# A change to a kernel

A Trainium2 kernel in raw Bass. Each change is traced through the code before it is run; then its result is given, and at the end why.

## The inputs

From the reference program:

~~~python
kernel_name = 'mk_adj_ffn_d1_adj_r2_e4d03a'
~~~

The reference program's inputs, by name, type and shape:

~~~text
x: float32 [16, 512, 256]
adj: float32 [16, 512, 512]
L0_gnn_W1: float32 [512, 256]
L0_gnn_b1: float32 [512]
L0_gnn_gamma: float32 [512]
L0_gnn_beta: float32 [512]
L0_gnn_W2: float32 [256, 512]
L0_gnn_b2: float32 [256]
L0_ffn_weight: float32 [256, 256]
~~~

## The kernel

This version passes the check below. Parts that the changes do not touch are left out, as marked.

~~~python
import concourse.bass as bass
from concourse import mybir
from concourse.alu_op_type import AluOpType as ALU
from contextlib import ExitStack
def adjacency_gnn_then_fp8_ffn(nc, x, adj, W1, b1, gamma, beta, W2, b2, ffn_w, out):
    FP32, FP16, BF16, U32 = mybir.dt.float32, mybir.dt.float16, mybir.dt.bfloat16, mybir.dt.uint32
    ACT = mybir.ActivationFunctionType
    AX = mybir.AxisListType
    ALL_REDUCE_MAX = bass.bass_isa.ReduceOp.max
    PART = 128
    G, C, D = x.shape
    F = W1.shape[0]
    TILES = C // PART
    DT = D // PART
    FT = F // PART
    assert (TILES, DT, FT) == (4, 2, 4) and G % 2 == 0 and G >= 6 and W2.shape == (D, F) and ffn_w.shape == (D, D)
    PAIRS = TILES // 2
    EPS = 1e-5
    FP8_MAX = 448.0
    AMAX_FLOOR = 1e-12
    SMALLEST = 1.2e-38
    M_SCALE = 64.0
    Z_DOWN = 1.0 / 16.0
    Z_SCALE = M_SCALE * Z_DOWN
    W_SCALE = 256.0
    X_DOWN = 1.0 / 16.0
    X_SCALE = W_SCALE * X_DOWN
    EXPONENT = 0x7F800000
    WEIGHT_FLOOR = 1e-30
    ROUND_FLOOR = 1.5 * 2.0 ** -6
    ROUND_SCALE = float(2 ** 20 - 1)
    W_PAD = 4
    U_STRIDE = D + 2
# ... lines 34 to 37 left out
    with ExitStack() as ctx:
        def sb(name, shape, dt):
            return ctx.enter_context(nc.sbuf_tensor(name, shape, dt))
        rows = sb("rows", [PART, 240], FP32)
        taken = [0]
        def small(*shape):
            size = 1
            for s in shape:
                size *= s
            at, taken[0] = taken[0], taken[0] + size
            part = rows[:, at:at + size]
            return part if len(shape) == 1 else part.rearrange("p (a b) -> p a b", b=shape[1])
        def sem(name):
            return ctx.enter_context(nc.semaphore(name))
        x1 = sb("x1", [PART, G, TILES, D], FP32)
        v = sb("v", [PART, G, TILES, D], FP32)
        w1_hi = sb("w1_hi", [PART, DT, F], FP16)
        w1_lo = sb("w1_lo", [PART, DT, F], FP16)
        w2_hi = sb("w2_hi", [PART, FT, D], FP16)
        w2_lo = sb("w2_lo", [PART, FT, D], FP16)
        wq = sb("wq", [PART, DT, D], BF16)
        b1_all = sb("b1_all", [PART, F], FP32)
        b2_all = sb("b2_all", [PART, D], FP32)
        gamma_col = sb("gamma_col", [PART, FT], FP32)
        beta_col = sb("beta_col", [PART, FT], FP32)
        ident = sb("ident", [PART, PART], FP32)
        ident16 = sb("ident16", [PART, PART], FP16)
        ident_bf = sb("ident_bf", [PART, PART], BF16)
        bias_row = sb("bias_row", [PART, PAIRS, D], FP16)
        bias_lhs = sb("bias_lhs", [PART, PART], FP16)
        edge_w = sb("edge_w", [PART, TILES, G, W_PAD], BF16)
        edge_w_now = sb("edge_w_now", [PART, TILES, W_PAD], BF16)
        adj_in = sb("adj_in", [PART, TILES, C], FP32)
        H = [sb(f"H{p}", [PART, TILES, C], FP16) for p in range(2)]
        HT = [sb(f"HT{p}", [PART, TILES, C], FP16) for p in range(2)]
# ... lines 73 to 123 left out
        dinv_mul = small(2)
        bias_mul = small(1)
        bias_col = small(DT)
        ffn_scale = small(8)
        setup = v[:, G - 8:G, :, :].rearrange("p g k d -> p (g k d)")
        w1_raw = setup[:, 0:1024].rearrange("p (k d) -> p k d", k=FT)
        w2_raw = setup[:, 1024:2048].rearrange("p (k f) -> p k f", k=DT)
        w1T_raw = setup[:, 2048:3072].rearrange("p (k f) -> p k f", k=DT)
        w2T_raw = setup[:, 3072:4096].rearrange("p (k d) -> p k d", k=FT)
        w2g_raw = setup[:, 4096:5120].rearrange("p (k d) -> p k d", k=FT)
        edge_rows = setup[:, 5120:5632]
        edge_cols = setup[:, 5632:5696].rearrange("p (k g) -> p k g", k=TILES)
        edge_rest = setup[:, 5696:5760].rearrange("p (k g) -> p k g", k=TILES)
        edge_rest2 = setup[:, 5760:5824].rearrange("p (k g) -> p k g", k=TILES)
        bias_f = setup[:, 6144:6400]
        bias_lo_f = setup[:, 6400:6528].bitcast(FP16)
        bias_hi_f = setup[:, 6528:6656].bitcast(FP16)
        ffn_raw = setup[:, 7168:7680]
        wq_in, wq_rounder, wq_sum = adj_in[:, 0, :], adj_in[:, 1, :], adj_in[:, 2, :]
        q_abs = [h[:, 2 * p:2 * p + 2, :].rearrange("p a b -> p (a b)") for p in range(2)]
        q_sum = [adj_in[:, 2 * p:2 * p + 2, :].rearrange("p a b -> p (a b)") for p in range(2)]
        q_rounder = [H[p][:, :, :].rearrange("p a b -> p (a b)").bitcast(FP32) for p in range(2)]
        q_nat = [HT[p][:, 0:2, :].rearrange("p a b -> p (a b)").bitcast(BF16) for p in range(2)]
        qT = [HT[p][:, 2:4, :].bitcast(BF16) for p in range(2)]
        bank = [ctx.enter_context(nc.psum_tensor(f"bank{i}", [PART, 512], FP32)) for i in range(8)]
        def p_bank(j, at):
            return bank[7] if (j, at) == (3, 1) else bank[j % 3]
        p2_banks = [bank[1], bank[2], bank[0], bank[1]]
        o_banks = [bank[2], bank[0], bank[1], bank[2]]
        t_banks = [bank[3], bank[4], bank[5], bank[3]]
        z_banks = [bank[4], bank[5]]
        x_banks = [bank[3], bank[4]]
        a_banks = [bank[5], bank[3], bank[4], bank[5]]
        ht_banks = [bank[6], bank[7]]
        d_bank = bank[6]
        y_banks = [[bank[0], bank[1]], [bank[2], bank[3]]]
        qT_banks = [bank[6], bank[7]]
        x_in, adj_fetched = sem("x_in"), sem("adj_fetched")
        w1_in, w2_in, ffn_in, edge_in, vec_in = sem("w1_in"), sem("w2_in"), sem("ffn_in"), sem("edge_in"), sem("vec_in")
# ... lines 163 to 167 left out
        w2g_done, bias_col_psum, bias_col_done, bias_out = sem("w2g_done"), sem("bias_col_psum"), sem("bias_col_done"), sem("bias_out")
        w1_hi_done, w2_hi_done, weights_done, edge_w_done, bias_done = (
            sem("w1_hi_done"), sem("w2_hi_done"), sem("weights_done"), sem("edge_w_done"), sem("bias_done"))
        x_six_done, v_six_done, deg_steps, dinv1_done, dinv2_done = (
            sem("x_six_done"), sem("v_six_done"), sem("deg_steps"), sem("dinv1_done"), sem("dinv2_done"))
        x_moments, x_rstd_done, x_var_done, u_done, u_hi_done, u_lo_done, base_half, base_done = (
            sem("x_moments"), sem("x_rstd_done"), sem("x_var_done"), sem("u_done"), sem("u_hi_done"),
            sem("u_lo_done"), sem("base_half"), sem("base_done"))
        H_done, HT_psum, HT_done, edge_w_copied = sem("H_done"), sem("HT_psum"), sem("HT_done"), sem("edge_w_copied")
        p_psum, binv_done, m_hi_done, m_lo_done = sem("p_psum"), sem("binv_done"), sem("m_hi_done"), sem("m_lo_done")
        z_psum, z_hi_done, z_lo_done = sem("z_psum"), sem("z_hi_done"), sem("z_lo_done")
        d_psum, dve_chain = sem("d_psum"), sem("dve_chain")
        a_psum, a_done, relu_done, mean_done, sq_done = sem("a_psum"), sem("a_done"), sem("relu_done"), sem("mean_done"), sem("sq_done")
        h_var_done, h_rstd_done, h_shift_done = sem("h_var_done"), sem("h_rstd_done"), sem("h_shift_done")
        h_done, h_done_pool = sem("h_done"), sem("h_done_pool")
        hT_psum, hT_hi_done, hT_lo_done = sem("hT_psum"), sem("hT_hi_done"), sem("hT_lo_done")
        xw_psum, xw_hi_done, xw_lo_done = sem("xw_psum"), sem("xw_hi_done"), sem("xw_lo_done")
        p2_psum, m2_hi_done, m2_lo_done = sem("p2_psum"), sem("m2_hi_done"), sem("m2_lo_done")
        o_psum, x1_done, v_moments = sem("o_psum"), sem("x1_done"), sem("v_moments")
        v_var_done, v_shift_done, v_rstd_done, v_done, v_amax_done = (
            sem("v_var_done"), sem("v_shift_done"), sem("v_rstd_done"), sem("v_done"), sem("v_amax_done"))
        row_amax_done, all_amax_done, ffn_scales_done = sem("row_amax_done"), sem("all_amax_done"), sem("ffn_scales_done")
        q_abs_done, q_rounder_done, q_sum_done, q_done = sem("q_abs_done"), sem("q_rounder_done"), sem("q_sum_done"), sem("q_done")
        qT_psum, qT_done, y_psum, y_done, out_stored = sem("qT_psum"), sem("qT_done"), sem("y_psum"), sem("y_done"), sem("out_stored")
        block = ctx.enter_context(nc.Block())
        def wait(eng, semaphore, count):
            if isinstance(count, int) and count <= 0:
                return
            eng.wait_ge(semaphore, count)
        def run_steps(eng, step):
            for n in range(3):
                step(n, n % 2, n)
            with eng.Fori(3, G - 2, 2) as n:
                step(n, 1, None)
                step(n + 1, 0, None)
            for n in range(G - 1, G + 2):
                step(n, n % 2, n)
        def run_ffn_steps(eng, step):
            for n in range(2):
                step(n, n % 2, n)
            with eng.Fori(2, G - 3, 2) as n:
                step(n, 0, None)
                step(n + 1, 1, None)
            for n in range(G - 2, G + 2):
                step(n, n % 2, n)
        def first_order(at):
            if at == 1:
                return ((True, (0, 1, 2, 3)), (False, (0, 1, 2, 3)))
            return ((True, (0, 1, 2)), (False, (0, 1, 2)), (True, (3,)), (False, (3,)))
        def live(at, g_ahead):
            return at is None or 0 <= at + g_ahead < G
        @block.sync
        def _(sp):
            def fetch_x(g):
                wait(sp, x_in, 16 * g)
                sp.dma_start(x1[:, bass.ds(g, 1), :, :], x_dram[bass.ds(g, 1)].rearrange("g p k d -> p g k d")).then_inc(x_in, 16)
            def fetch_adj(g):
                wait(sp, H_done, g)
                sp.dma_start(adj_in[:, :, :], adj_dram[bass.ds(g, 1)].rearrange("g p k e -> p (g k) e")).then_inc(adj_fetched, 16)
            fetch_x(0)
# ... lines 228 to 230 left out
            sp.dma_start(w2_raw, W2.rearrange("(k p) f -> p k f", p=PART)).then_inc(w2_in, 16)
            sp.dma_start(ffn_raw.rearrange("p (k d) -> p k d", k=DT), ffn_w.rearrange("(k p) d -> p k d", p=PART)).then_inc(ffn_in, 16)
            with sp.Fori(1, G - 1) as g:
                fetch_adj(g)
# ... lines 235 to 241 left out
        def _(pool):
# ... lines 243 to 252 left out
            def x_inverse_std(g):
                pool.wait_ge(x_moments, g + 1)
                nc.gpsimd.tensor_tensor(x_var[:, :], x_mv[:, :, 1], eps_col[:, :], ALU.add).then_inc(x_var_done, 1)
                pool.wait_ge(x_var_done, g + 1)
                nc.gpsimd.tensor_tensor(x_rstd[:, :], x_var[:, :], minus_half[:, :], ALU.pow).then_inc(x_rstd_done, 1)
            def u_low(g):
                pool.wait_ge(u_hi_done, g + 1)
                wait(pool, p_psum, TILES * g)
                nc.gpsimd.tensor_tensor(u_lo[:, :, :], u[:, :, :], u_hi[:, :, 0:D], ALU.subtract).then_inc(u_lo_done, 1)
            def make_base(g):
                nc.gpsimd.tensor_tensor(u[:, :, :], u[:, :, :], b2_all[:, :].unsqueeze(1).to_broadcast([PART, TILES, D]), ALU.add).then_inc(base_half, 1)
                pool.wait_ge(base_half, g + 1)
                nc.gpsimd.tensor_tensor(pool_gate[:, :], eps_col[:, :], eps_col[:, :], ALU.add)
                base = x1[:, bass.ds(g, 1), :, :].rearrange("p g k d -> p (g k) d")
                nc.gpsimd.tensor_tensor(base, base, u[:, :, :], ALU.add).then_inc(base_done, 1)
            def fetch_edge_w(g):
                wait(pool, d_psum, g)
                nc.gpsimd.tensor_copy(edge_w_now[:, :, :], edge_w[:, :, bass.ds(g, 1), :].rearrange("p k g c -> p (k g) c")).then_inc(edge_w_copied, 1)
            def normalise_h(g):
# ... lines 272 to 283 left out
            def v_inverse_std(g):
                pool.wait_ge(v_moments, g + 1)
                nc.gpsimd.tensor_tensor(v_var[:, :], v_mv[:, :, 1], eps_col[:, :], ALU.add).then_inc(v_var_done, 1)
                nc.gpsimd.tensor_scalar(v_neg_mean[:, :], v_mv[:, :, 0], -1.0, 0.0, ALU.mult, ALU.add).then_inc(v_var_done, 1)
                pool.wait_ge(v_var_done, 2 * (g + 1))
                nc.gpsimd.tensor_tensor(v_rstd[:, :], v_var[:, :], minus_half[:, :], ALU.pow).then_inc(v_rstd_done, 1)
                pool.wait_ge(v_rstd_done, g + 1)
                nc.gpsimd.tensor_tensor(v_shift[:, :], v_neg_mean[:, :], v_rstd[:, :], ALU.mult).then_inc(v_shift_done, 1)
# ... lines 292 to 302 left out
            def step(n, par, at):
                if live(at, 1):
                    x_inverse_std(n + 1)
                    u_low(n + 1)
                    if at != 0:
                        make_base(n + 1)
                    fetch_edge_w(n + 1)
                if at == 0:
                    pool.wait_ge(amax_rows, 4)
                    nc.gpsimd.partition_all_reduce(w_amax_all[:, 1:4], w_amax[:, 1:4], PART, ALL_REDUCE_MAX).then_inc(amax_all, 1)
                if live(at, 0):
                    normalise_h(n)
                if at == 0:
                    make_base(1)
                if live(at, -1):
                    v_inverse_std(n - 1)
            run_steps(pool, step)
            pool.wait_ge(row_amax_done, 1)
            nc.gpsimd.partition_all_reduce(ffn_scale[:, 1:2], ffn_scale[:, 0:1], PART, ALL_REDUCE_MAX).then_inc(all_amax_done, 1)
            def ffn_step(n, par, at):
                if live(at, 0):
                    pool.wait_ge(q_sum_done, n + 1)
                    wait(pool, qT_psum, n - 1)
                    nc.gpsimd.tensor_tensor(q_nat[par], q_sum[par], q_rounder[par], ALU.subtract).then_inc(q_done, 1)
            run_ffn_steps(pool, ffn_step)
        @block.scalar
        def _(act):
            act.wait_ge(edge_rows_zero, 1)
            act.dma_start(edge_rows[0:G, :], edge_w_dram).then_inc(edge_in, 16)
            act.dma_start(b1_all[:, :], b1.partition_broadcast(PART)).then_inc(vec_in, 16)
# ... lines 333 to 336 left out
            def u_high(g):
                act.wait_ge(u_done, TILES * (g + 1))
                wait(act, p_psum, TILES * g)
                nc.scalar.activation(u_hi[:, :, 0:D], u[:, :, :], ACT.Copy).then_inc(u_hi_done, 1)
            u_high(0)
            for k in range(DT):
                act.wait_ge(w1_T, k + 1)
                nc.scalar.activation(w1T_raw[:, k, :], bank[3 + k][:, :], ACT.Copy).then_inc(w1T_copied, 1)
            def step(n, par, at):
                for is_m, tiles in first_order(at):
                    for j in tiles:
                        if at == 0 and j == 3 and is_m:
                            act.wait_ge(scales_done, 1)
                            for k in range(DT):
                                nc.scalar.activation(w1_hi[:, k, :], w1T_raw[:, k, :], ACT.Copy, scale=w_mul[:, 0:1]).then_inc(w1_hi_done, 1)
                        if is_m and live(at, 0):
                            act.wait_ge(binv_done, TILES * n + j + 1)
                            nc.scalar.activation(m_hi[:, j, :], p_bank(j, at)[:, 0:D], ACT.Copy, scale=binv64[:, j:j + 1]).then_inc(m_hi_done, 1)
                        if not is_m and live(at, -1):
                            act.wait_ge(hT_psum, TILES * (n - 1) + j + 1)
                            nc.scalar.activation(hT_hi[:, j, :], t_banks[j][:, :], ACT.Copy).then_inc(hT_hi_done, 1)
                if live(at, 0):
                    for k in range(DT):
                        act.wait_ge(z_psum, DT * n + k + 1)
                        nc.scalar.activation(z_hi[:, k, :], z_banks[k][:, :], ACT.Copy, scale=Z_DOWN).then_inc(z_hi_done, 1)
                if at == 0:
                    for q in range(PAIRS):
                        act.wait_ge(w2_T, q + 1)
                        nc.scalar.activation(w2T_raw[:, 2 * q:2 * q + 2, :].rearrange("p k d -> p (k d)"), bank[1 + q][:, :], ACT.Copy).then_inc(w2T_copied, 1)
                if live(at, -2):
                    act.wait_ge(v_shift_done, n - 1)
                    for t in range(TILES):
                        nc.scalar.activation(v[:, bass.ds(n - 2, 1), t, :].rearrange("p g d -> p (g d)"), x1[:, bass.ds(n - 2, 1), t, :].rearrange("p g d -> p (g d)"), ACT.Identity,
                                             bias=v_shift[:, t:t + 1], scale=v_rstd[:, t:t + 1]).then_inc(v_done, 1)
                if live(at, -1):
                    act.wait_ge(xw_psum, PAIRS * (n - 1) + 1)
                    nc.scalar.activation(xw_hi[:, 0:2, :].rearrange("p a d -> p (a d)"), x_banks[0][:, :], ACT.Copy, scale=X_DOWN).then_inc(xw_hi_done, 1)
                if live(at, 1) and at != 0:
                    u_high(n + 1)
                if live(at, -1):
                    act.wait_ge(xw_psum, PAIRS * (n - 1) + 2)
                    nc.scalar.activation(xw_hi[:, 2:4, :].rearrange("p a d -> p (a d)"), x_banks[1][:, :], ACT.Copy, scale=X_DOWN).then_inc(xw_hi_done, 1)
                if live(at, 0):
                    for t in range(TILES):
                        if at == 0 and t == 2:
                            u_high(1)
                        act.wait_ge(a_done, TILES * n + t + 1)
                        nc.scalar.activation(h[:, t, :], h[:, t, :], ACT.Relu, accum_out=h_sum[:, t:t + 1]).then_inc(relu_done, 1)
                for is_m, t in ((True, 0), (True, 1), (False, 0), (True, 2), (False, 1), (True, 3), (False, 2), (False, 3)):
                    if (is_m, t) == (False, 0) and live(at, 0):
                        act.wait_ge(mean_done, n + 1)
                    if is_m and live(at, -1):
                        act.wait_ge(p2_psum, TILES * (n - 1) + t + 1)
                        nc.scalar.activation(m_hi[:, t, :], p2_banks[t][:, 0:D], ACT.Copy, scale=binv[1 - par][:, t:t + 1]).then_inc(m2_hi_done, 1)
                    if not is_m and live(at, 0):
                        nc.scalar.activation(squares[t], h[:, t, :], ACT.Square, bias=h_neg_mean[:, t:t + 1],
                                             accum_out=h_sq[:, t:t + 1]).then_inc(sq_done, 1)
                if at == 0:
                    act.wait_ge(scales_done, 2)
                    nc.scalar.activation(w2_hi[:, :, :], w2g_raw, ACT.Copy, scale=w_mul[:, 1:2]).then_inc(w2_hi_done, 1)
                if live(at, 0):
                    act.wait_ge(h_shift_done, n + 1)
                    for t in range(2):
                        nc.scalar.activation(h[:, t, :], h[:, t, :], ACT.Identity,
                                             bias=h_shift[:, t:t + 1], scale=h_rstd[:, t:t + 1]).then_inc(h_done, 1)
            run_steps(act, step)
            act.wait_ge(ffn_scales_done, 1)
            def magnitude(g, par, first):
                if not first:
                    act.wait_ge(q_rounder_done, g - 1)
                nc.scalar.activation(q_abs[par], v[:, bass.ds(g, 1), :, :].rearrange("p g k d -> p (g k d)"), ACT.Abs,
                                     scale=ffn_scale[:, 4:5]).then_inc(q_abs_done, 1)
            magnitude(0, 0, True)
            magnitude(1, 1, True)
            def ffn_step(n, par, at):
                if live(at, 2):
                    magnitude(n + 2, par, False)
                if live(at, 0):
                    act.wait_ge(qT_psum, n + 1)
                    wait(act, y_psum, PAIRS * (n - 1))
                    nc.scalar.activation(qT[par], qT_banks[par][:, :].bitcast(BF16).rearrange("p (k c) -> p k c", k=DT),
                                         ACT.Copy).then_inc(qT_done, 1)
            run_ffn_steps(act, ffn_step)
        @block.vector
        def _(dve):
            chain = [0]
            def link(ins, k=1):
                chain[0] += k
                ins.then_inc(setup_vec, 1)
                dve.wait_ge(setup_vec, chain[0])
# ... lines 427 to 432 left out
            def x_statistics(g):
                dve.wait_ge(x_in, 16 * (g + 1))
                nc.vector.memset(dve_gate[:, 0:1], 0.0)
                for t in range(TILES):
                    nc.vector.bn_stats(x_six[:, t, :], x1[:, bass.ds(g, 1), t, :].rearrange("p g d -> p (g d)")).then_inc(x_six_done, 1)
                dve.wait_ge(x_six_done, TILES * (g + 1))
                nc.vector.memset(dve_gate[:, 1:2], 0.0)
                for t in range(TILES):
                    ins = nc.vector.bn_aggr(x_mv[:, t, :], x_six[:, t, :])
                ins.then_inc(x_moments, 1)
            def make_u(g):
                dve.wait_ge(x_rstd_done, g + 1)
                wait(dve, base_done, g)
                for t in range(TILES):
                    nc.vector.tensor_scalar(u[:, t, :], x1[:, bass.ds(g, 1), t, :].rearrange("p g d -> p (g d)"),
                                            x_mv[:, t, 0:1], x_rstd[:, t:t + 1], ALU.subtract, ALU.mult).then_inc(u_done, 1)
            def make_mask(g, par):
                dve.wait_ge(adj_fetched, 16 * (g + 1))
                nc.vector.tensor_scalar(H[par][:, :, :], adj_in[:, :, :], 0.0, None, ALU.not_equal).then_inc(H_done, 1)
            x_statistics(0)
            make_u(0)
# ... lines 454 to 466 left out
            def scale_w1():
                dve.wait_ge(amax_all, 1)
                link(nc.vector.tensor_scalar(w_safe[:, 0:1], w_amax_all[:, 0:1], WEIGHT_FLOOR, None, ALU.max))
                link(nc.vector.tensor_scalar(w_pow2[:, 0:1].bitcast(U32), w_safe[:, 0:1].bitcast(U32), EXPONENT, None, ALU.bitwise_and))
                link(nc.vector.reciprocal(w_inv[:, 0:1], w_pow2[:, 0:1]))
                nc.vector.tensor_scalar(w_mul[:, 0:1], w_inv[:, 0:1], W_SCALE, None, ALU.mult).then_inc(scales_done, 1)
                link(nc.vector.tensor_scalar(dinv_mul[:, 0:1], w_pow2[:, 0:1], 1.0 / (Z_SCALE * W_SCALE), None, ALU.mult))
            def magnitudes():
                dve.wait_ge(ffn_in, 16)
                nc.vector.tensor_reduce(w_amax[:, 3:4], ffn_raw, AX.X, ALU.max, apply_absolute_value=True).then_inc(amax_rows, 1)
                dve.wait_ge(w2g_done, 1)
                nc.vector.tensor_reduce(w_amax[:, 1:2], w2g_raw, AX.XY, ALU.max, apply_absolute_value=True).then_inc(amax_rows, 1)
                dve.wait_ge(bias_col_done, 1)
                link(nc.vector.tensor_reduce(w_amax[:, 2:3], bias_col[:, :], AX.X, ALU.max, apply_absolute_value=True))
                nc.vector.tensor_scalar(w_amax[:, 2:3], w_amax[:, 2:3], 1.0 / F, None, ALU.mult).then_inc(amax_rows, 1)
            def scale_w2():
                dve.wait_ge(amax_all, 2)
                link(nc.vector.tensor_tensor(w_safe[:, 1:2], w_amax_all[:, 1:2], w_amax_all[:, 2:3], ALU.max))
                link(nc.vector.tensor_scalar(w_safe[:, 1:2], w_safe[:, 1:2], WEIGHT_FLOOR, None, ALU.max))
                link(nc.vector.tensor_scalar(w_pow2[:, 1:2].bitcast(U32), w_safe[:, 1:2].bitcast(U32), EXPONENT, None, ALU.bitwise_and))
                link(nc.vector.reciprocal(w_inv[:, 1:2], w_pow2[:, 1:2]))
                nc.vector.tensor_scalar(w_mul[:, 1:2], w_inv[:, 1:2], W_SCALE, None, ALU.mult).then_inc(scales_done, 1)
                nc.vector.tensor_scalar(bias_mul[:, :], w_inv[:, 1:2], X_SCALE, None, ALU.mult)
                link(nc.vector.tensor_scalar(dinv_mul[:, 1:2], w_pow2[:, 1:2], 1.0 / X_SCALE, None, ALU.mult))
                nc.vector.tensor_scalar(dinv2[0][:, :], dinv[:, :], dinv_mul[:, 1:2], None, ALU.mult).then_inc(dinv2_done, 1)
            def finish_w2():
                dve.wait_ge(w2_hi_done, 1)
                nc.vector.scalar_tensor_tensor(w2_lo[:, :, :], w2g_raw, w_mul[:, 1:2], w2_hi[:, :, :],
                                               ALU.mult, ALU.subtract).then_inc(weights_done, 1)
                dve.wait_ge(bias_T, 1)
                nc.vector.tensor_scalar(bias_f, bank[3][:, D:2 * D], bias_mul[:, :], None, ALU.mult).then_inc(bias_out, 1)
                dve.wait_ge(bias_out, 1)
                link(nc.vector.tensor_copy(bias_hi_f, bias_f))
                link(nc.vector.tensor_tensor(bias_lo_f, bias_f, bias_hi_f, ALU.subtract))
                for q in range(PAIRS):
                    nc.vector.tensor_copy(bias_row[0:1, q, :], bias_hi_f[0:1, :]).then_inc(bias_done, 1)
                    nc.vector.tensor_copy(bias_row[32:33, q, :], bias_lo_f[32:33, :]).then_inc(bias_done, 1)
            def round_ffn_weight():
                link(nc.vector.tensor_scalar(w_safe[:, 3:4], w_amax_all[:, 3:4], AMAX_FLOOR, None, ALU.max))
                link(nc.vector.reciprocal(w_inv[:, 3:4], w_safe[:, 3:4]))
                link(nc.vector.tensor_scalar(w_mul[:, 3:4], w_inv[:, 3:4], FP8_MAX, None, ALU.mult))
                link(nc.vector.reciprocal(ffn_scale[:, 6:7], w_mul[:, 3:4]))
                link(nc.vector.tensor_scalar(wq_in, ffn_raw, w_mul[:, 3:4], None, ALU.mult))
                link(nc.vector.scalar_tensor_tensor(wq_rounder, wq_in, -1.0, wq_in, ALU.mult, ALU.max))
                link(nc.vector.tensor_scalar(wq_rounder, wq_rounder, ROUND_FLOOR, ROUND_SCALE, ALU.max, ALU.mult))
                link(nc.vector.tensor_tensor(wq_sum, wq_in, wq_rounder, ALU.add))
                link(nc.vector.tensor_tensor(wq[:, :, :].rearrange("p k d -> p (k d)"), wq_sum, wq_rounder, ALU.subtract))
            def step(n, par, at):
                def maskT_out(j):
                    dve.wait_ge(HT_psum, 2 * n + j + 1)
                    nc.vector.tensor_copy(HT[par][:, 2 * j:2 * j + 2, :].rearrange("p a c -> p (a c)"),
                                          ht_banks[j][:, :].bitcast(FP16)).then_inc(HT_done, 1)
                def m_low(j):
                    dve.wait_ge(m_hi_done, TILES * n + j + 1)
                    nc.vector.scalar_tensor_tensor(m_lo[:, j, :], p_bank(j, at)[:, 0:D], binv64[:, j:j + 1], m_hi[:, j, :],
                                                   ALU.mult, ALU.subtract).then_inc(m_lo_done, 1)
                def h_low(t):
                    dve.wait_ge(hT_hi_done, TILES * (n - 1) + t + 1)
                    nc.vector.tensor_tensor(hT_lo[:, t, :], t_banks[t][:, :], hT_hi[:, t, :], ALU.subtract).then_inc(hT_lo_done, 1)
                def invert_count(j):
                    dve.wait_ge(p_psum, TILES * n + j + 1)
                    nc.vector.tensor_scalar(count64[:, j:j + 1], p_bank(j, at)[:, D:D + 1], 1.0, 1.0 / M_SCALE, ALU.max, ALU.mult).then_inc(dve_chain, 1)
                    dve.wait_ge(dve_chain, 5 * n + j + 1)
                    nc.vector.reciprocal(binv64[:, j:j + 1], count64[:, j:j + 1]).then_inc(binv_done, 1)
                m_before_h = ((maskT_out, 0), (invert_count, 0), (invert_count, 1), (m_low, 0), (invert_count, 2), (m_low, 1), (m_low, 2))
                h_before_m = ((h_low, 0), (h_low, 1))
                m_last = ((invert_count, 3), (maskT_out, 1), (m_low, 3))
                h_last = ((h_low, 2), (h_low, 3))
                order = m_before_h + h_before_m + m_last + h_last
                if at == 1:
                    order = ((maskT_out, 0), (maskT_out, 1), *((work, j) for work in (invert_count, m_low, h_low) for j in range(TILES)))
                for work, j in order:
                    if at == 1 and (work, j) == (h_low, 0):
                        finish_w2()
                    if live(at, -1 if work is h_low else 0):
                        work(j)
                    if at == 0 and (work, j) == (maskT_out, 0):
                        scale_w1()
                if at == G:
                    round_ffn_weight()
                if live(at, 0):
                    dve.wait_ge(binv_done, TILES * (n + 1))
                    nc.vector.tensor_scalar(binv[par][:, :], binv64[:, :], 1.0 / M_SCALE, None, ALU.mult).then_inc(dve_chain, 1)
                if live(at, -2):
                    nc.vector.bn_stats(v_six[:, TILES - 1, :], x1[:, bass.ds(n - 2, 1), TILES - 1, :].rearrange("p g d -> p (g d)")).then_inc(v_six_done, 1)
                    dve.wait_ge(v_six_done, TILES * (n - 1))
                    nc.vector.memset(dve_gate[:, 2:3], 0.0)
                    for t in range(TILES):
                        ins = nc.vector.bn_aggr(v_mv[:, t, :], v_six[:, t, :])
                    ins.then_inc(v_moments, 1)
                if live(at, 1) and at != 0:
                    x_statistics(n + 1)
                if at == 0:
                    for k in range(DT):
                        dve.wait_ge(w1_hi_done, k + 1)
                        nc.vector.scalar_tensor_tensor(w1_lo[:, k, :], w1T_raw[:, k, :], w_mul[:, 0:1], w1_hi[:, k, :],
                                                       ALU.mult, ALU.subtract).then_inc(weights_done, 1)
                if live(at, 0):
                    for k in range(DT):
                        dve.wait_ge(z_hi_done, DT * n + k + 1)
                        nc.vector.scalar_tensor_tensor(z_lo[:, k, :], z_banks[k][:, :], Z_DOWN, z_hi[:, k, :],
                                                       ALU.mult, ALU.subtract).then_inc(z_lo_done, 1)
                if live(at, 1) and at != 0:
                    make_u(n + 1)
                if live(at, 0):
                    dve.wait_ge(d_psum, n + 1)
                    nc.vector.tensor_reduce(deg[:, :], d_bank[:, 0:TILES * W_PAD].rearrange("p (k c) -> p k c", c=W_PAD), AX.X, ALU.add).then_inc(deg_steps, 1)
                    dve.wait_ge(deg_steps, 4 * n + 1)
                    nc.vector.tensor_scalar(deg_pos[:, :], deg[:, :], 0.0, None, ALU.is_gt)
                    nc.vector.tensor_scalar(deg_safe[:, :], deg[:, :], SMALLEST, None, ALU.max).then_inc(deg_steps, 1)
                    dve.wait_ge(deg_steps, 4 * n + 2)
                    nc.vector.reciprocal(deg_inv[:, :], deg_safe[:, :]).then_inc(deg_steps, 1)
                    dve.wait_ge(deg_steps, 4 * n + 3)
                    nc.vector.tensor_tensor(dinv[:, :], deg_inv[:, :], deg_pos[:, :], ALU.mult).then_inc(deg_steps, 1)
                    dve.wait_ge(deg_steps, 4 * n + 4)
                    nc.vector.tensor_scalar(dinv1[:, :], dinv[:, :], dinv_mul[:, 0:1], None, ALU.mult).then_inc(dinv1_done, 1)
                    if at != 0:
                        nc.vector.tensor_scalar(dinv2[par][:, :], dinv[:, :], dinv_mul[:, 1:2], None, ALU.mult).then_inc(dinv2_done, 1)
                for q in range(PAIRS):
                    if q == 1 and live(at, -2):
                        dve.wait_ge(v_done, TILES * (n - 1))
                        nc.vector.tensor_reduce(v_amax[:, bass.ds(n - 2, 1)], v[:, bass.ds(n - 2, 1), :, :].rearrange("p g k d -> p (g k) d"), AX.XY, ALU.max, apply_absolute_value=True).then_inc(v_amax_done, 1)
                    if live(at, -1):
                        dve.wait_ge(xw_hi_done, PAIRS * (n - 1) + q + 1)
                        nc.vector.scalar_tensor_tensor(xw_lo[:, 2 * q:2 * q + 2, :].rearrange("p a d -> p (a d)"), x_banks[q][:, :], X_DOWN,
                                                       xw_hi[:, 2 * q:2 * q + 2, :].rearrange("p a d -> p (a d)"),
                                                       ALU.mult, ALU.subtract).then_inc(xw_lo_done, 1)
                if at == 0:
                    x_statistics(1)
                if live(at, 0):
# ... lines 597 to 607 left out
                    dve.wait_ge(relu_done, TILES * (n + 1))
                    nc.vector.tensor_scalar(h_neg_mean[:, :], h_sum[:, :], -1.0 / F, None, ALU.mult).then_inc(mean_done, 1)
                if at == 0:
                    dve.wait_ge(bias_col_psum, 1)
                    nc.vector.tensor_copy(bias_col[:, :], bank[3][:, 0:DT]).then_inc(bias_col_done, 1)
                if live(at, -1):
                    for t in range(TILES):
                        dve.wait_ge(m2_hi_done, TILES * (n - 1) + t + 1)
                        nc.vector.scalar_tensor_tensor(m_lo[:, t, :], p2_banks[t][:, 0:D], binv[1 - par][:, t:t + 1], m_hi[:, t, :],
                                                       ALU.mult, ALU.subtract).then_inc(m2_lo_done, 1)
                if live(at, 1) and at != 0:
                    make_mask(n + 1, 1 - par)
# ... lines 620 to 639 left out
            dve.wait_ge(all_amax_done, 1)
            link(nc.vector.tensor_scalar(ffn_scale[:, 2:3], ffn_scale[:, 1:2], AMAX_FLOOR, None, ALU.max))
            link(nc.vector.reciprocal(ffn_scale[:, 3:4], ffn_scale[:, 2:3]))
            link(nc.vector.tensor_scalar(ffn_scale[:, 4:5], ffn_scale[:, 3:4], FP8_MAX, None, ALU.mult))
            nc.vector.reciprocal(ffn_scale[:, 5:6], ffn_scale[:, 4:5]).then_inc(ffn_scales_done, 1)
            dve.wait_ge(ffn_scales_done, 1)
            link(nc.vector.tensor_tensor(ffn_scale[:, 7:8], ffn_scale[:, 5:6], ffn_scale[:, 6:7], ALU.mult))
            def rounder(g, par):
                dve.wait_ge(q_abs_done, g + 1)
                nc.vector.tensor_scalar(q_rounder[par], q_abs[par], ROUND_FLOOR, ROUND_SCALE, ALU.max, ALU.mult).then_inc(q_rounder_done, 1)
            rounder(0, 0)
            def ffn_step(n, par, at):
                if live(at, 0):
                    dve.wait_ge(q_rounder_done, n + 1)
                    nc.vector.scalar_tensor_tensor(q_sum[par], v[:, bass.ds(n, 1), :, :].rearrange("p g k d -> p (g k d)"), ffn_scale[:, 4:5],
                                                   q_rounder[par], ALU.mult, ALU.add).then_inc(q_sum_done, 1)
                if live(at, 1):
                    wait(dve, q_done, n)
                    rounder(n + 1, 1 - par)
                if live(at, -2):
                    for q in range(PAIRS):
                        dve.wait_ge(y_psum, PAIRS * (n - 2) + q + 1)
                        row = x1[:, bass.ds(n - 2, 1), 2 * q:2 * q + 2, :].rearrange("p g k d -> p (g k d)")
                        nc.vector.scalar_tensor_tensor(row, y_banks[par][q][:, :], ffn_scale[:, 7:8], row,
                                                       ALU.mult, ALU.add).then_inc(y_done, 1)
            run_ffn_steps(dve, ffn_step)
        @block.tensor
        def _(pe):
            pe.wait_ge(ident_done, 1)
            pe.wait_ge(edge_in, 16)
            for k in range(TILES):
                ins = nc.tensor.transpose(bank[2][:, PART * k:PART * (k + 1)], edge_rows[:, PART * k:PART * (k + 1)], ident[:, :])
            ins.then_inc(edge_rows_T, 1)
            pe.wait_ge(w1_in, 16)
            for k in range(DT):
                for f in range(FT):
                    ins = nc.tensor.transpose(bank[3 + k][:, PART * f:PART * (f + 1)], w1_raw[:, f, PART * k:PART * (k + 1)], ident[:, :])
                ins.then_inc(w1_T, 1)
            pe.wait_ge(ident16_done, 2)
            pe.wait_ge(consts_done, 5)
            def step(n, par, at):
                mask, maskT, old_mask, old_maskT = H[par], HT[par], H[1 - par], HT[1 - par]
                if live(at, 0):
                    pe.wait_ge(H_done, n + 1)
                    wait(pe, deg_steps, 4 * n - 3)
                    for j in range(2):
                        for e in range(2):
# ... lines 687 to 692 left out
                def edge_sums(j):
                    if at == 0 and j == 2:
                        pe.wait_ge(edge_w_done, 3)
                    if j < 3:
                        wait(pe, x1_done, TILES * (n - 2) + j + 2)
                    elif at == 1:
                        pe.wait_ge(HT_done, 2 * (n + 1))
                    else:
                        pe.wait_ge(m_lo_done, TILES * n + 1)
                    for k in range(TILES):
                        nc.tensor.matmul(p_bank(j, at)[:, 0:D + 1], mask[:, k, PART * j:PART * (j + 1)], u_hi[:, k, 0:D + 1],
                                         start=(k == 0), stop=False)
                        ins = nc.tensor.matmul(p_bank(j, at)[:, 0:D], mask[:, k, PART * j:PART * (j + 1)], u_lo[:, k, :],
                                               start=False, stop=(k == TILES - 1))
                    ins.then_inc(p_psum, 1)
                def spread_bias():
                    pe.wait_ge(bias_col_done, 1)
                    for o in range(DT):
                        ins = nc.tensor.matmul(bank[3][:, D + PART * o:D + PART * (o + 1)], bias_col[:, o:o + 1].to_broadcast([PART, PART]),
                                               ident[:, :], start=True, stop=True)
                    ins.then_inc(bias_T, 1)
                def transpose_h(t):
                    pe.wait_ge((h_done, h_done_pool)[t // 2], 2 * (n - 1) + t % 2 + 1)
                    if t == 3:
                        pe.wait_ge(hT_lo_done, TILES * (n - 1) + 1)
                    for k in range(FT):
                        ins = nc.tensor.transpose(t_banks[t][:, PART * k:PART * (k + 1)], h[:, t, PART * k:PART * (k + 1)], ident[:, :])
                    ins.then_inc(hT_psum, 1)
                for is_m, tiles in first_order(at):
                    for j in tiles:
                        if is_m and live(at, 0):
                            edge_sums(j)
                            if (at, j) == (1, 3):
                                spread_bias()
                                pe.wait_ge(bias_out, 1)
                        if not is_m and live(at, -1):
                            transpose_h(j)
                if live(at, 0):
                    pe.wait_ge(HT_done, 2 * n + 1)
                    if at == 0:
                        pe.wait_ge(w1T_copied, DT)
                    for d in range(DT):
                        wait(pe, hT_lo_done, TILES * (n - 1) + 2 + d)
                        for k in range(TILES):
                            if d == 0:
                                pe.wait_ge(m_lo_done, TILES * n + k + 1)
                                if k == 2:
                                    pe.wait_ge(HT_done, 2 * (n + 1))
                            nc.tensor.matmul(z_banks[d][:, :], m_hi[:, k, PART * d:PART * (d + 1)], maskT[:, k, :], start=(k == 0), stop=False)
                            ins = nc.tensor.matmul(z_banks[d][:, :], m_lo[:, k, PART * d:PART * (d + 1)], maskT[:, k, :],
                                                   start=False, stop=(k == TILES - 1))
                        ins.then_inc(z_psum, 1)
                    pe.wait_ge(edge_w_copied, n + 1)
                    for t in range(TILES):
                        for k in range(TILES):
                            ins = nc.tensor.matmul(d_bank[:, W_PAD * t:W_PAD * (t + 1)], maskT[:, k, PART * t:PART * (t + 1)],
                                                   edge_w_now[:, k, :], start=(k == 0), stop=(k == TILES - 1))
                    ins.then_inc(d_psum, 1)
                if at == 0:
                    pe.wait_ge(w2_in, 16)
                    for q in range(PAIRS):
                        pe.wait_ge(m_lo_done, q + 2)
                        for kk in range(2):
                            for o in range(DT):
                                f = 2 * q + kk
                                ins = nc.tensor.transpose(bank[1 + q][:, D * kk + PART * o:D * kk + PART * (o + 1)],
                                                          w2_raw[:, o, PART * f:PART * (f + 1)], ident[:, :])
                        ins.then_inc(w2_T, 1)
# ... lines 761 to 778 left out
                if live(at, 0):
# ... lines 780 to 782 left out
                    for t in range(TILES):
                        if t in (1, 2):
                            wait(pe, xw_lo_done, PAIRS * (n - 1) + t)
                        if t == 3:
                            pe.wait_ge(a_done, TILES * n + 1)
# ... lines 788 to 817 left out
                if live(at, -1):
                    for k in range(TILES):
                        pe.wait_ge(m2_lo_done, TILES * (n - 1) + max(k, 1) + 1)
                        for t in (range(1) if k < 2 else range(2)):
                            for kk in (range(3) if (t, k) == (1, 2) else (k,)):
                                nc.tensor.matmul(o_banks[t][:, 0:D], old_maskT[:, kk, PART * t:PART * (t + 1)], m_hi[:, kk, :], start=(kk == 0), stop=False)
                                ins = nc.tensor.matmul(o_banks[t][:, 0:D], old_maskT[:, kk, PART * t:PART * (t + 1)], m_lo[:, kk, :],
                                                       start=False, stop=(kk == TILES - 1))
                            if k == TILES - 1:
                                ins.then_inc(o_psum, 1)
                    for t in (2, 3):
                        if t == 3:
                            pe.wait_ge(x1_done, TILES * (n - 1) + 1)
                        for k in range(TILES):
                            nc.tensor.matmul(o_banks[t][:, 0:D], old_maskT[:, k, PART * t:PART * (t + 1)], m_hi[:, k, :], start=(k == 0), stop=False)
                            ins = nc.tensor.matmul(o_banks[t][:, 0:D], old_maskT[:, k, PART * t:PART * (t + 1)], m_lo[:, k, :],
                                                   start=False, stop=(k == TILES - 1))
                        ins.then_inc(o_psum, 1)
            run_steps(pe, step)
            def transpose_q(g, par):
                pe.wait_ge(q_done, g + 1)
                for k in range(DT):
                    for t in range(TILES):
                        ins = nc.tensor.transpose(qT_banks[par][:, :].bitcast(BF16)[:, C * k + PART * t:C * k + PART * (t + 1)],
                                                  q_nat[par][:, D * t + PART * k:D * t + PART * (k + 1)], ident_bf[:, :])
                ins.then_inc(qT_psum, 1)
            def ffn_step(n, par, at):
                if live(at, 0):
                    transpose_q(n, par)
                    pe.wait_ge(qT_done, n + 1)
                    for q in range(PAIRS):
                        wait(pe, y_done, PAIRS * (n - 2) + q + 1)
                        for tt in range(2):
                            t = 2 * q + tt
                            for k in range(DT):
                                ins = nc.tensor.matmul(y_banks[par][q][:, D * tt:D * (tt + 1)], qT[par][:, k, PART * t:PART * (t + 1)], wq[:, k, :],
                                                       start=(k == 0), stop=(k == DT - 1))
                        ins.then_inc(y_psum, 1)
            pe.wait_ge(x1_done, TILES * G)
            run_ffn_steps(pe, ffn_step)
_INS = ["x", "adj", "L0_gnn_W1", "L0_gnn_b1", "L0_gnn_gamma", "L0_gnn_beta", "L0_gnn_W2", "L0_gnn_b2", "L0_ffn_weight"]
def kernel(**inputs):
# ... lines 860 to 865 left out
    for name in _INS:
        a = _np.ascontiguousarray(inputs[name])
        arrays[f"in_{name}_dram"] = a
        args.append(nc.dram_tensor(f"in_{name}_dram", a.shape, _mybir.dt.from_np(a.dtype), kind="ExternalInput").ap())
    shape = arrays["in_x_dram"].shape
    args.append(nc.dram_tensor("out_0_dram", shape, _mybir.dt.float32, kind="ExternalOutput").ap())
# ... lines 872 to 875 left out
~~~

## The check

Each version is built for the chip and then run in the instruction-level simulator with its race detector on. The run must end, and the outputs must be finite and agree with the reference within bounds. A version can fail by a data race, a semaphore race, a deadlock, NaN or inf, wrong values, a read of memory that it has not written, or a refusal by the build. The simulator fills memory that was never written with NaN and refuses most reads of bytes that still belong to an earlier tile.

## Change 1, to the kernel above

~~~diff
--- before.py
+++ after.py
@@ -56,6 +56,7 @@
         w2_hi = sb("w2_hi", [PART, FT, D], FP16)
         w2_lo = sb("w2_lo", [PART, FT, D], FP16)
         wq = sb("wq", [PART, DT, D], BF16)
+        ffn_raw = sb("ffn_raw", [PART, DT * D], FP32)[:, :]
         b1_all = sb("b1_all", [PART, F], FP32)
         b2_all = sb("b2_all", [PART, D], FP32)
         gamma_col = sb("gamma_col", [PART, FT], FP32)
@@ -138,7 +139,6 @@
         bias_f = setup[:, 6144:6400]
         bias_lo_f = setup[:, 6400:6528].bitcast(FP16)
         bias_hi_f = setup[:, 6528:6656].bitcast(FP16)
-        ffn_raw = setup[:, 7168:7680]
         wq_in, wq_rounder, wq_sum = adj_in[:, 0, :], adj_in[:, 1, :], adj_in[:, 2, :]
         q_abs = [h[:, 2 * p:2 * p + 2, :].rearrange("p a b -> p (a b)") for p in range(2)]
         q_sum = [adj_in[:, 2 * p:2 * p + 2, :].rearrange("p a b -> p (a b)") for p in range(2)]
@@ -188,6 +188,7 @@
             sem("v_var_done"), sem("v_shift_done"), sem("v_rstd_done"), sem("v_done"), sem("v_amax_done"))
         row_amax_done, all_amax_done, ffn_scales_done = sem("row_amax_done"), sem("all_amax_done"), sem("ffn_scales_done")
         q_abs_done, q_rounder_done, q_sum_done, q_done = sem("q_abs_done"), sem("q_rounder_done"), sem("q_sum_done"), sem("q_done")
+        q_ends_done = sem("q_ends_done")
         qT_psum, qT_done, y_psum, y_done, out_stored = sem("qT_psum"), sem("qT_done"), sem("y_psum"), sem("y_done"), sem("out_stored")
         block = ctx.enter_context(nc.Block())
         def wait(eng, semaphore, count):
@@ -210,6 +211,11 @@
                 step(n + 1, 1, None)
             for n in range(G - 2, G + 2):
                 step(n, n % 2, n)
+        def wait_q(eng, g, at):
+            if at in (0, G - 1):
+                eng.wait_ge(q_ends_done, 1 if at == 0 else 2)
+            else:
+                eng.wait_ge(q_done, g)
         def first_order(at):
             if at == 1:
                 return ((True, (0, 1, 2, 3)), (False, (0, 1, 2, 3)))
@@ -320,7 +326,7 @@
             pool.wait_ge(row_amax_done, 1)
             nc.gpsimd.partition_all_reduce(ffn_scale[:, 1:2], ffn_scale[:, 0:1], PART, ALL_REDUCE_MAX).then_inc(all_amax_done, 1)
             def ffn_step(n, par, at):
-                if live(at, 0):
+                if live(at, 0) and at not in (0, G - 1):
                     pool.wait_ge(q_sum_done, n + 1)
                     wait(pool, qT_psum, n - 1)
                     nc.gpsimd.tensor_tensor(q_nat[par], q_sum[par], q_rounder[par], ALU.subtract).then_inc(q_done, 1)
@@ -494,7 +500,7 @@
                 nc.vector.scalar_tensor_tensor(w2_lo[:, :, :], w2g_raw, w_mul[:, 1:2], w2_hi[:, :, :],
                                                ALU.mult, ALU.subtract).then_inc(weights_done, 1)
                 dve.wait_ge(bias_T, 1)
-                nc.vector.tensor_scalar(bias_f, bank[3][:, D:2 * D], bias_mul[:, :], None, ALU.mult).then_inc(bias_out, 1)
+                nc.vector.tensor_scalar(bias_f, bank[6][:, D:2 * D], bias_mul[:, :], None, ALU.mult).then_inc(bias_out, 1)
                 dve.wait_ge(bias_out, 1)
                 link(nc.vector.tensor_copy(bias_hi_f, bias_f))
                 link(nc.vector.tensor_tensor(bias_lo_f, bias_f, bias_hi_f, ALU.subtract))
@@ -536,14 +542,12 @@
                 if at == 1:
                     order = ((maskT_out, 0), (maskT_out, 1), *((work, j) for work in (invert_count, m_low, h_low) for j in range(TILES)))
                 for work, j in order:
-                    if at == 1 and (work, j) == (h_low, 0):
-                        finish_w2()
                     if live(at, -1 if work is h_low else 0):
                         work(j)
                     if at == 0 and (work, j) == (maskT_out, 0):
                         scale_w1()
-                if at == G:
-                    round_ffn_weight()
+                if at == 1:
+                    finish_w2()
                 if live(at, 0):
                     dve.wait_ge(binv_done, TILES * (n + 1))
                     nc.vector.tensor_scalar(binv[par][:, :], binv64[:, :], 1.0 / M_SCALE, None, ALU.mult).then_inc(dve_chain, 1)
@@ -554,6 +558,8 @@
                     for t in range(TILES):
                         ins = nc.vector.bn_aggr(v_mv[:, t, :], v_six[:, t, :])
                     ins.then_inc(v_moments, 1)
+                if at == G + 1:
+                    round_ffn_weight()
                 if live(at, 1) and at != 0:
                     x_statistics(n + 1)
                 if at == 0:
@@ -653,9 +659,13 @@
                     dve.wait_ge(q_rounder_done, n + 1)
                     nc.vector.scalar_tensor_tensor(q_sum[par], v[:, bass.ds(n, 1), :, :].rearrange("p g k d -> p (g k d)"), ffn_scale[:, 4:5],
                                                    q_rounder[par], ALU.mult, ALU.add).then_inc(q_sum_done, 1)
+                if live(at, 1) and at != 0:
+                    wait_q(dve, n - 1, None if at is None else at - 1)
                 if live(at, 1):
-                    wait(dve, q_done, n)
                     rounder(n + 1, 1 - par)
+                if at in (0, G - 1):
+                    dve.wait_ge(q_sum_done, n + 1)
+                    nc.vector.tensor_tensor(q_nat[par], q_sum[par], q_rounder[par], ALU.subtract).then_inc(q_ends_done, 1)
                 if live(at, -2):
                     for q in range(PAIRS):
                         dve.wait_ge(y_psum, PAIRS * (n - 2) + q + 1)
@@ -708,7 +718,7 @@
                 def spread_bias():
                     pe.wait_ge(bias_col_done, 1)
                     for o in range(DT):
-                        ins = nc.tensor.matmul(bank[3][:, D + PART * o:D + PART * (o + 1)], bias_col[:, o:o + 1].to_broadcast([PART, PART]),
+                        ins = nc.tensor.matmul(bank[6][:, D + PART * o:D + PART * (o + 1)], bias_col[:, o:o + 1].to_broadcast([PART, PART]),
                                                ident[:, :], start=True, stop=True)
                     ins.then_inc(bias_T, 1)
                 def transpose_h(t):
@@ -724,7 +734,6 @@
                             edge_sums(j)
                             if (at, j) == (1, 3):
                                 spread_bias()
-                                pe.wait_ge(bias_out, 1)
                         if not is_m and live(at, -1):
                             transpose_h(j)
                 if live(at, 0):
@@ -743,6 +752,8 @@
                                                    start=False, stop=(k == TILES - 1))
                         ins.then_inc(z_psum, 1)
                     pe.wait_ge(edge_w_copied, n + 1)
+                    if at == 1:
+                        pe.wait_ge(bias_out, 1)
                     for t in range(TILES):
                         for k in range(TILES):
                             ins = nc.tensor.matmul(d_bank[:, W_PAD * t:W_PAD * (t + 1)], maskT[:, k, PART * t:PART * (t + 1)],
@@ -834,8 +845,8 @@
                                                    start=False, stop=(k == TILES - 1))
                         ins.then_inc(o_psum, 1)
             run_steps(pe, step)
-            def transpose_q(g, par):
-                pe.wait_ge(q_done, g + 1)
+            def transpose_q(g, par, at):
+                wait_q(pe, g, at)
                 for k in range(DT):
                     for t in range(TILES):
                         ins = nc.tensor.transpose(qT_banks[par][:, :].bitcast(BF16)[:, C * k + PART * t:C * k + PART * (t + 1)],
@@ -843,7 +854,7 @@
                 ins.then_inc(qT_psum, 1)
             def ffn_step(n, par, at):
                 if live(at, 0):
-                    transpose_q(n, par)
+                    transpose_q(n, par, at)
                     pe.wait_ge(qT_done, n + 1)
                     for q in range(PAIRS):
                         wait(pe, y_done, PAIRS * (n - 2) + q + 1)
~~~

### Trace

**Step 1. The diff, hunk by hunk.**
- `ffn_raw` becomes its own SBUF tensor of 512 FP32 (2048 bytes per partition), and its view `setup[:, 7168:7680]` goes.
- A semaphore `q_ends_done` and a helper `wait_q` are added.
- Pool's `ffn_step` skips `at` 0 and G-1, so `q_done` gets G-2 increments.
- `finish_w2` reads `bank[6]` instead of `bank[3]`, and now runs after the whole order at `at == 1`.
- `round_ffn_weight` moves from `at == G` to `at == G + 1`, after the `v_moments` group.
- Vector's `ffn_step` waits through `wait_q`, and for the end graphs writes `q_nat[par]` itself.
- `spread_bias` writes `bank[6]`. PE's `bias_out` wait moves to just before the degree matmuls.
- `transpose_q` takes `at` and waits through `wait_q`.

**Step 2. `ffn_raw`.** The fetch `sp.dma_start(ffn_raw.rearrange(...)).then_inc(ffn_in, 16)` writes the new tensor. `magnitudes()` waits `ffn_in` 16 before the first read, and `round_ffn_weight` follows on the same engine. No unwritten byte is read. The old view lay in `v`, which the late call could have found overwritten; the separate tensor removes that. Growth is 2 KiB. The allocation list is partly left out, so no total can be formed.

**Step 3. Bank 6 at `at == 1`.** Bank 6 is `ht_banks[0]` and `d_bank`. Does `spread_bias` overwrite the mask transposes before they are copied out? It comes after `edge_sums(3)`, which at `at == 1` waits `HT_done` for 2*(1+1) = 4, so both `maskT_out` copies of graph 1 have finished. The degree read of graph 0 is covered by `wait(pe, deg_steps, 4 * n - 3)` = 1, and `bias_col_done` covers the source. The two FP32 matmuls write columns 256 to 511 with `start=True`, each complete in itself. The next printed PE write to bank 6 is the degree group, behind `pe.wait_ge(bias_out, 1)`, which is met after vector's read has completed. The bank collision the Trainium skill describes in "PSUM — Partial Sum Buffer" is therefore closed here.

**Step 4. Deadlock through the later `finish_w2`?** At step 1 vector does all `h_low` work first, which needs `hT_hi_done`, hence PE's `transpose_h`. PE issues `spread_bias` and then the transposes without waiting for `bias_out`. The z matmuls need `m_lo_done`, `HT_done` and `hT_lo_done`, all produced before `finish_w2`. It then needs `w2_hi_done` (scalar, step 0) and `bias_T` (already issued). PE stops at `bias_out` only after z, and vector reaches it before needing `d_psum`. The chain ends.

**Step 5. `round_ffn_weight` at G+1.** It writes `adj_in`, last read by `make_mask(G-1)` in vector's step G-2. Its operations are linked. Does PE read `wq` too early, since `x1_done` may fill before this step? PE's first FFN wait is `wait_q(pe, 0, 0)`, that is `q_ends_done >= 1`. That increment comes from a vector instruction after the linked `wq` write. Ordered. The `ffn_scale` column 6 write also precedes `ffn_scale[:, 7:8]`.

**Step 6. Counts of `q_done`.** Pool subtracts graphs 1 to G-2, so graph g finishes at `q_done = g`, which is what `wait_q` asks. For graph 0 PE waits ends 1, for graph G-1 ends 2. Vector at n = 1 waits ends 1; at n = 2 it waits `q_done >= 1`; at G-2 it waits `q_done >= G-3`. Each covers the earlier reader of `q_rounder[1 - par]`. At n = 0 the call `rounder(1, 1)` needs no such wait. These hold.

**Step 7. Graph 0 on vector.** `dve.wait_ge(q_sum_done, 1)` orders the subtract after its source. `q_nat[0]` is in `HT[0]`, whose last main-loop reader is graph G-2's output matmul, before graph G-1's on PE. The final `x1_done` producer is in left-out lines; nothing printed shows an early write here.

**Step 8. Graph G-1 on vector.** Take G = 16, as the 64-column `edge_cols` split into 4 tiles suggests. Graph 15 writes `q_nat[1]`, the bytes that `transpose_q(13, 1, None)` reads. Pool's version carried `wait(pool, qT_psum, n - 1)` = 14, which means the transposes of graph 13 have finished. The new lines carry only `dve.wait_ge(q_sum_done, n + 1)` = 16, an increment from vector itself. Does another wait order the two?
- Vector step 14 waits `q_done >= 13`. That says Pool wrote graph 13's `q_nat[1]`, which merely lets PE start reading it.
- Vector step 14 then waits `y_psum` up to 2*12+2 = 26, graph 12's products. PE issues those before `transpose_q(13)`.
- Step 15's sum needs `rounder(15, 1)`, which needs `q_abs_done` 16. Scalar issues `magnitude(15)` at the start of its step 13, before its own `qT_psum >= 14` wait. Its previous wait, in step 12, was `qT_psum >= 13`, covering graph 12 only.
- The wait `y_psum >= 27`, which would imply graph 13's transposes, stands after the subtract in step 15.
Nothing reaches `qT_psum = 14` or anything later in PE's order. The suspicion stands: PE's read of `q_nat[1]` and vector's write to it are unordered.

**Step 9. Does the removed block leave the same gap at graph 0?** No: there `wait(pool, qT_psum, -1)` was empty. Middle graphs keep Pool's wait. Only the last graph loses it.

**Step 10. Weighing.** The bank 6 move, the bias waits and the `q_done` renumbering close. The unordered pair on `HT[1][:, 0:2, :]` exists for any even G of at least 6, whichever engine is faster in practice. Whether the values are damaged depends on timing, but a detector that follows semaphores should report the missing order. The forecast is a data race between vector's last `q_nat` subtract and the transposes of graph G-3.

Verdict before the run: it fails with a data race (chance of passing: 7 in 100).

### Result

The version failed with a data race.

~~~text
RaceCondition: Single-core race (core 0)
WRITE(HT1) without proper synchronization with prior op READ(HT1) which is PE instruction #3983, but this WRITE is only synchronized with PE instructions through #3982.
Prior Instruction I-3942 :  PE Matmult wait:S[q_done]>=R[PE_tmp_3920] out=[dt.bfloat16@bank7_set:[[1024, 128], [1, 128]]] in=[dt.bfloat16@ident_bf_set:[[128, 128], [1, 128]], dt.bfloat16@HT1_set:[[2048, 128], [1, 128]]] start_tensor_calc=True stop_tensor_calc=True is_transpose=True tile_size=(128, 128) tile_position=(0, 0) 
Current Instruction I-2117 : DVE TensorTensor wait:S[q_sum_done]>=16 out=[dt.bfloat16@HT1_set:[[2048, 128], [1, 1024]]] in=[dt.float32@adj_in_set+1024:[[2048, 128], [1, 1024]], dt.float32@H1_set:[[1024, 128], [1, 1024]]] op=AluOpType.subtract  update:S[q_ends_done]++1
~~~

## Trying a fix

Step 8 found this fault: I-2117, waiting `q_sum_done` 16, writes `q_nat[1]` in HT1 without order after I-3942, PE instruction #3983, which reads it into bank7. The vector subtract needs Pool's lost wait, `qT_psum` at `n - 1`, before it.

~~~diff
--- before.py
+++ after.py
@@ -666,4 +666,5 @@
                 if at in (0, G - 1):
                     dve.wait_ge(q_sum_done, n + 1)
+                    wait(dve, qT_psum, n - 1)
                     nc.vector.tensor_tensor(q_nat[par], q_sum[par], q_rounder[par], ALU.subtract).then_inc(q_ends_done, 1)
                 if live(at, -2):
~~~

For G = 16 the count is 14, reached when the transposes of graph 13 have finished; for graph 0 the helper emits nothing. PE reaches that count without the blocked subtract: graph 13 needs `q_done` 13, and graph 12's products need only `y_done` from vector step 12. No deadlock follows. The remaining risk is a second fault behind the first, perhaps through left-out lines, but the printed FFN waits and counts agree. Chance of passing: 92 in 100.

The patched version passed the check.

The run confirms that the added wait closes the reported pair and that no second fault shows in the simulator; the patched version was not run on a chip. It cures the fault, restores only Pool's old order and gives up no part of the change. The forecast's "graph 12's products need only `y_done`" is false: PE also waits `pe.wait_ge(qT_done, n + 1)`, here 13, which Scalar supplies without the blocked subtract.

## Why change 1 failed

A write into an alternating buffer has to be ordered after the last read of the same half, and a wait that the new data is ready does not give that order unless what it waits for is itself ordered after that read. The rule comes from the code and the message. Before the change, Pool's `wait(pool, qT_psum, n - 1)` stood before every subtract, the last one included.

A chip is exposed too: no semaphore in the failing version holds Vector back from bytes PE may still be reading, and the Trainium skill's "Trainium Architecture — The Big Picture" calls unsynced concurrent access to the same memory a real hazard. How often values would be damaged was not measured.

The trace in hindsight. Step 8 decided it.

Its sentence "Its previous wait, in step 12, was `qT_psum >= 13`" is true of Scalar's waits on `qT_psum`, but it leaves out two later waits: Scalar's step 12 ends with `y_psum >= 22`, and `magnitude(15)` waits `q_rounder_done >= 14` first. Neither reaches graph 13's transposes, so the finding stands.

The guess G = 16 in step 8 is confirmed by the awaited 16. Steps 2 and 7 touched left-out lines; the patched version's pass settles their doubts for the simulator, along with the bank 6 move, the deadlock question and the `q_done` counts of steps 3 to 6.

To carry over. When an instruction that overwrites an alternating buffer moves to another engine, list every wait it had on the old engine and find the order that each gave on the new one, by a wait or an explicit drain there or another chain of waits, above all the order after the last reader of the same half; a wait that the data was produced does not show that it was consumed.
